# Layer-1 edge loop: one-hot matrices moved to bf16, with the gathered queries and running maxima each split into three bf16 parts

A Trainium2 kernel in raw Bass, reviewed for correctness before it was run.

## The reference

~~~python
import numpy as np
import jax
import jax.numpy as jnp
def _softmax(x, axis=-1):
    return jax.nn.softmax(x, axis=axis)
def _gelu(x):
    return jax.nn.gelu(x, approximate=True)
def _silu(x):
    return jax.nn.silu(x)
def _sigmoid(x):
    return jax.nn.sigmoid(x)
def _layernorm(x, axis=-1, eps=1e-05):
    m = jnp.mean(x, axis=axis, keepdims=True)
    v = jnp.var(x, axis=axis, keepdims=True)
    return (x - m) / jnp.sqrt(v + eps)
def _scatter_add(tgt, idx, src, axis=0):
    return tgt.at[idx].add(src)
def _segment_sum(src, seg, n):
    return jax.ops.segment_sum(src, seg, n)
kernel_name = 'mk_gnn_preln_d2_gnn_r16_19786e'
def setup_inputs(seed: int=0):
    np.random.seed(seed)
    _w = jnp.asarray
    def _rec_inputs():
        import jax
        import jax.numpy as jnp
        _gk = jax.random.key(seed)
        x = -0.0001978 + 0.9998 * jax.random.normal(jax.random.fold_in(_gk, 1), (6250, 128), jnp.float32)
        _s = jax.random.randint(jax.random.fold_in(_gk, 2), (100000,), 0, 6250, jnp.int32)
        _d = jax.random.randint(jax.random.fold_in(_gk, 3), (100000,), 0, 6250, jnp.int32)
        _loop = jnp.arange(6250, dtype=jnp.int32)
        src = jnp.concatenate([_s, _d, _loop])
        dst = jnp.concatenate([_d, _s, _loop])
        _o = jnp.argsort(dst, stable=True)
        src = src[_o]
        dst = dst[_o]
        return (x, src, dst)
    x, src, dst = _rec_inputs()
    def _L0_gnn_setup():
        import jax, jax.numpy as jnp
        import numpy as np
        N_NODES = 3125
        N_EDGES = 50000
        D_MODEL = 128
        N_HEAD = 8
        key = jax.random.key(seed)
        k_e, k_x, k_q, k_k, k_v = jax.random.split(key, 5)
        bound = float(np.sqrt(6.0 / (D_MODEL + D_MODEL)))
        return {'edge_index': jax.random.randint(k_e, (2, N_EDGES), 0, N_NODES, dtype=jnp.int64), 'embeds': jax.random.normal(k_x, (N_NODES, D_MODEL), dtype=jnp.float32), 'Wq': jax.random.uniform(k_q, (D_MODEL, D_MODEL), jnp.float32, -bound, bound), 'Wk': jax.random.uniform(k_k, (D_MODEL, D_MODEL), jnp.float32, -bound, bound), 'Wv': jax.random.uniform(k_v, (D_MODEL, D_MODEL), jnp.float32, -bound, bound), 'gamma': jnp.ones((D_MODEL,), jnp.float32), 'beta': jnp.zeros((D_MODEL,), jnp.float32), 'n_head': N_HEAD}
    _L0_gnn_all = _L0_gnn_setup()
    _L0_gnn_in = {k: v for k, v in _L0_gnn_all.items() if k in ('Wq', 'Wk', 'Wv', 'gamma', 'beta')}
    del _L0_gnn_all
    def _L1_gnn_setup():
        import jax, jax.numpy as jnp
        import numpy as np
        N_NODES = 2500
        N_EDGES = 40000
        D_FEAT = 128
        key = jax.random.key(seed)
        k1, k2, k3, k4 = jax.random.split(key, 4)
        x = jax.random.normal(k1, (N_NODES, D_FEAT), dtype=jnp.float32)
        beta = jax.random.uniform(k2, (1,), dtype=jnp.float32)
        row = jax.random.randint(k3, (N_EDGES,), 0, N_NODES)
        col = (row + 1 + jax.random.randint(k4, (N_EDGES,), 0, N_NODES - 1)) % N_NODES
        edge_index = jnp.stack([row, col]).astype(jnp.int64)
        return {'x': x, 'beta': beta, 'edge_index': edge_index}
    _L1_gnn_all = _L1_gnn_setup()
    _L1_gnn_in = {k: v for k, v in _L1_gnn_all.items() if k in ('beta',)}
    del _L1_gnn_all
    return {'x': x, 'src': src, 'dst': dst, 'L0_gnn_Wq': _L0_gnn_in['Wq'], 'L0_gnn_Wk': _L0_gnn_in['Wk'], 'L0_gnn_Wv': _L0_gnn_in['Wv'], 'L0_gnn_gamma': _L0_gnn_in['gamma'], 'L0_gnn_beta': _L0_gnn_in['beta'], 'L1_gnn_beta': _L1_gnn_in['beta']}
def reference(x, src, dst, L0_gnn_Wq, L0_gnn_Wk, L0_gnn_Wv, L0_gnn_gamma, L0_gnn_beta, L1_gnn_beta):
    import jax
    import jax.numpy as jnp
    def _L0_gnn_ref(edge_index, embeds, Wq, Wk, Wv, gamma, beta, n_head):
        import jax, jax.numpy as jnp
        import numpy as np
        N_NODES = 3125
        N_EDGES = 50000
        D_MODEL = 128
        N_HEAD = 8
        rows, cols = (edge_index[0], edge_index[1])
        nvar, d_model = embeds.shape
        evar = rows.shape[0]
        hd = d_model // n_head
        rowE = embeds[rows]
        colE = embeds[cols]
        qE = (rowE @ Wq).reshape(evar, n_head, hd)
        kE = (colE @ Wk).reshape(evar, n_head, hd)
        vE = (colE @ Wv).reshape(evar, n_head, hd)
        att = jnp.einsum('ehd,ehd->eh', qE, kE)
        att = jnp.clip(att, -10.0, 10.0)
        expAtt = jnp.exp(att)
        attNorm = jax.ops.segment_sum(expAtt, rows, num_segments=nvar)[rows]
        att = expAtt / (attNorm + 1e-08)
        resE = (att[..., None] * vE).reshape(evar, d_model)
        res = jax.ops.segment_sum(resE, rows, num_segments=nvar)
        res = res + embeds
        mean = jnp.mean(res, axis=-1, keepdims=True)
        var = jnp.mean(jnp.square(res - mean), axis=-1, keepdims=True)
        res = (res - mean) * jax.lax.rsqrt(var + 1e-06) * gamma + beta
        return res
    def _L1_gnn_ref(x, beta, edge_index):
        import jax, jax.numpy as jnp
        import numpy as np
        N_NODES = 2500
        N_EDGES = 40000
        D_FEAT = 128
        num_nodes = x.shape[0]
        row, col = (edge_index[0], edge_index[1])
        loop = jnp.arange(num_nodes, dtype=row.dtype)
        row = jnp.concatenate([row, loop])
        col = jnp.concatenate([col, loop])
        norm = jnp.linalg.norm(x, axis=1)
        alpha = jnp.sum(x[row] * x[col], axis=1) / (norm[row] * norm[col])
        alpha = alpha * beta[0]
        amax = jax.ops.segment_max(alpha, row, num_segments=num_nodes)
        alpha = jnp.exp(alpha - amax[row])
        denom = jax.ops.segment_sum(alpha, row, num_segments=num_nodes)
        alpha = alpha / denom[row]
        out = jax.ops.segment_sum(alpha[:, None] * x[col], row, num_segments=num_nodes)
        return out
    edge_index = jnp.stack([src, dst])
    h = jnp.maximum(_layernorm(x, axis=-1), 0.0)
    x = x + _L0_gnn_ref(edge_index, h, L0_gnn_Wq, L0_gnn_Wk, L0_gnn_Wv, L0_gnn_gamma, L0_gnn_beta, 8)
    h = jnp.maximum(_layernorm(x, axis=-1), 0.0)
    x = x + _L1_gnn_ref(h, L1_gnn_beta, edge_index)
    return x
_drawn_inputs = setup_inputs
def setup_inputs(seed=0):
    import zlib
    import numpy as np
    out = dict(_drawn_inputs(seed))
    spreads = {'L0_gnn_gamma': (1.0, 0.2), 'L0_gnn_beta': (0.0, 0.1)}
    factors = {}
    for name, (base, spread) in spreads.items():
        noise = np.random.default_rng([zlib.crc32(name.encode()), seed]).standard_normal(out[name].shape)
        drawn = base * np.exp(spread * noise) if base else spread * noise
        out[name] = jnp.asarray(drawn.astype(out[name].dtype))
    for name, factor in factors.items():
        out[name] = (out[name] * factor).astype(out[name].dtype)
    return out
~~~

## The kernel before

This version passed the check below.

Parts that the change does not touch are left out, as marked.

~~~python
import concourse.bass as bass
from concourse import mybir
from contextlib import ExitStack
P = 128
N = 6250
D = 128
HEADS = 8
HD = D // HEADS
E = 206250
NBLK = (N + P - 1) // P
NPAD = NBLK * P
NBUK = NBLK + 1
TAIL = N - (NBLK - 1) * P
LASTB = NBLK - 1
STEP = 10
CHUNK = 90
SPC = CHUNK // STEP
PLACED_AT, FLIP_AT, SIGN_AT, START_AT, STAGE_AT, ROWS_AT, ADDR_AT, HOT_AT, ROWI_AT = 3, 6, 1, 4, 8, 8, 8, 1, 13
CROW = CHUNK * NBUK // 9
NCHUNK = 18
COLS = NCHUNK * CHUNK
LASTROW = E - (P - 1) * COLS
PAD_SRC = P * NBLK
BATCH = 5
BATCHES = CHUNK // BATCH
BRING = 6
GT = 4
GE = GT * P
ROW = GT
CG = (P * CHUNK + NBUK * (ROW - 1) + ROW * P - 1) // (ROW * P)
ALL_ROWS = (E + NCHUNK * NBLK * (ROW - 1)) // ROW
GROUPS = (ALL_ROWS + NBLK * (P - 1)) // P
ROOM = GROUPS + NCHUNK * CG
NT = GT * GROUPS
PACK = 256
RING0 = 6
RING1 = 8
AW0 = D + HEADS
AW1 = D + 1
TW = D + 2
QKV_TILES = 4
f32 = mybir.dt.float32
bf16 = mybir.dt.bfloat16
i32 = mybir.dt.int32
ALU = mybir.AluOpType
ACT = mybir.ActivationFunctionType
AX_X = mybir.AxisListType.X
ds = bass.ds
def need(eng, semaphore, value):
    if isinstance(value, int) and value <= 0:
        return
    eng.wait_ge(semaphore, value)
class Chain:
    def __init__(self, eng, semaphore):
        self.eng, self.semaphore, self.count = eng, semaphore, 0
    def __call__(self, instruction):
        self.count += 1
        instruction.then_inc(self.semaphore, 1)
        self.eng.wait_ge(self.semaphore, self.count)
def over(ap, n):
    return ap.unsqueeze(2).broadcast_to((ap.shape[0], ap.shape[1], n))
def under(ap, n):
    return ap.unsqueeze(1).broadcast_to((ap.shape[0], n, ap.shape[1]))
def sort_and_project(nc, mem, dram, ins):
    src, dst, x, wq, wk, wv, gamma, beta, cos_beta = ins
    with ExitStack() as ctx:
        def sb(name, shape, dt=f32):
            return ctx.enter_context(nc.sbuf_tensor(name, shape, dt))
        def sem(name):
            return ctx.enter_context(nc.semaphore(name))
        iota, ident, x_sb, q_sb = mem["iota"], mem["ident"], mem["x"], mem["q"]
        h_sb = mem["h"][:, 0:NBLK * D].rearrange("p (t f) -> p t f", f=D)
        slots, loc_f, blkid, gb_sb, cb_sb = mem["slots"], mem["loc"], mem["blkid"], mem["gb"], mem["cb"]
        PS = mem["psum"]
        ends = sb("ends", [P, 2 * COLS], i32)
        src_i, dst_i = ends[:, 0:COLS], ends[:, COLS:2 * COLS]
        blk_b = sb("blk_b", [P, COLS], bf16)
        pk_f = sb("pk_f", [P, COLS])
        tri = sb("tri", [P, P])
        tri_b = sb("tri_b", [P, P], bf16)
        bidiag = sb("bidiag", [P, P])
        ones_b = sb("ones_b", [P, 1], bf16)
        ones_2 = sb("ones_2", [2, P], bf16)
        zeros_b = sb("zeros_b", [1, P], bf16)
        iota_g = sb("iota_g", [P, GROUPS])
        rho = sb("rho", [P, CG])
        keep = sb("keep", [P, 1])
        room = sb("room", [P, NCHUNK])
        by_bucket = sb("by_bucket", [P, 2 * COLS])
        cnt = by_bucket[:, 0:COLS]
        off = by_bucket[:, COLS:2 * COLS]
        start = by_bucket[:, 0:CG * P // 2].bitcast(bf16)
        offc = sb("offc", [P, NCHUNK * NBUK], i32)
        cnt_row = mem["acc"][0:1, 0:2 * CHUNK * NBUK].rearrange("p (r c) -> p r c", r=2)
        offrow = mem["acc"][0:2, 0:CHUNK * NBUK].bitcast(bf16).rearrange("p (r c) -> p r c", r=2)
        row_no = mem["h"][:, 0:CG * P]
        free = CG * P
        bucket_no = mem["h"][:, free:free + NBUK * CHUNK // 2].bitcast(bf16).rearrange("p (b c) -> p b c", c=CHUNK)
        free += NBUK * CHUNK // 2
        off_parts = mem["h"][:, free:free + NCHUNK * NBUK].bitcast(bf16).rearrange("p (h k) -> p h k", h=2)
        hot = q_sb.rearrange("p t f -> p (t f)").bitcast(bf16)[:, 0:2 * NBUK * CHUNK].rearrange(
            "p (r b c) -> p r b c", r=2, c=CHUNK)
        ranked = sb("ranked", [P, 2, NBUK * STEP])
# ... lines 104 to 224 left out
        def _(sp):
# ... lines 226 to 239 left out
            with sp.Fori(0, NCHUNK // 2) as t:
                for r in range(2):
                    sp.wait_ge(s_cntrow, 6 * t + 3 * r + 3)
                    sp.dma_start(dram["counts"][ds(2 * t + r, 1), :], cnt_row[:, r, :]).then_inc(s_cntd[r], 16)
            for r in range(2):
                sp.wait_ge(s_cntd[r], 16 * (NCHUNK // 2))
# ... lines 246 to 248 left out
            for part in range(2):
                sp.dma_start(dram["offs"][part].rearrange("(k c) b -> c k b", c=CHUNK),
                             off_parts[0:CHUNK, part, :].rearrange("c (k b) -> c k b", b=NBUK)).then_inc(s_offd, 16)
            sp.wait_ge(s_offd, 32)
            offs = dram["offs"].rearrange("h (k c) b -> h k (c b)", c=CHUNK)
            for r in range(2):
                sp.dma_start(offrow[:, r:r + 1, :], offs[:, r:r + 1, :]).then_inc(s_row[r], 16)
            with sp.Fori(1, NCHUNK // 2) as t:
                for r in range(2):
                    sp.wait_ge(s_rank, 2 * SPC * t - SPC * (1 - r))
                    sp.dma_start(offrow[:, r:r + 1, :], offs[:, ds(2 * t + r, 1), :]).then_inc(s_row[r], 16)
            for b in range(0, NBLK, QKV_TILES):
                n = min(QKV_TILES, NBLK - b)
# ... lines 262 to 270 left out
        def _(pool):
            nc.gpsimd.iota(iota[:, :], [[1, P]], base=0, channel_multiplier=0,
                           allow_small_or_imprecise_dtypes=True).then_inc(s_const, 1)
            nc.gpsimd.iota(iota_g[:, :], [[1, GROUPS]], base=0, channel_multiplier=0,
                           allow_small_or_imprecise_dtypes=True).then_inc(s_const, 1)
            nc.gpsimd.memset(ident[:, :], 0.0).then_inc(s_pool, 1)
            nc.gpsimd.memset(tri[:, :], 1.0).then_inc(s_pool, 1)
            nc.gpsimd.iota(bucket_no, [[1, NBUK], [0, CHUNK]], base=0, channel_multiplier=0,
                           allow_small_or_imprecise_dtypes=True).then_inc(s_const, 1)
            nc.gpsimd.iota(row_no, [[1, CG * P]], base=0, channel_multiplier=0,
                           allow_small_or_imprecise_dtypes=True).then_inc(s_const, 1)
            nc.gpsimd.memset(bidiag[:, :], 0.0).then_inc(s_pool, 1)
            nc.gpsimd.memset(keep[:, :], 1.0).then_inc(s_pool, 1)
            nc.gpsimd.iota(rho[:, :], [[P, CG]], base=0, channel_multiplier=1,
                           allow_small_or_imprecise_dtypes=True).then_inc(s_const, 1)
            nc.gpsimd.iota(room[:, :], [[CG * P, NCHUNK]], base=GROUPS * P, channel_multiplier=0,
                           allow_small_or_imprecise_dtypes=True).then_inc(s_pool, 1)
            pool.wait_ge(s_pool, 5)
            nc.gpsimd.affine_select(out=ident[:, :], in_=ident[:, :], compare_op=ALU.not_equal, fill=1.0,
# ... lines 290 to 315 left out
        def _(pe):
# ... lines 317 to 319 left out
            def count(t):
                for r in range(2):
                    pe.wait_ge(s_hot, 2 * t + r + 1)
                    for m in range(3):
# ... lines 324 to 326 left out
                        for i in range(3):
                            last = nc.tensor.matmul(cnt_ps[k][:, i, :], ones_b[:, :],
                                                    flat[:, (3 * m + i) * CROW:(3 * m + i + 1) * CROW],
                                                    start=True, stop=True)
                        last.then_inc(s_cnt, 1)
            count(0)
            with pe.Fori(1, NCHUNK // 2) as t:
                count(t)
            pe.wait_ge(s_gcount, 2)
            nc.tensor.matmul(base_ps, tri[0:NBUK, 0:NBUK], bk[0:NBUK, 1:2], start=True, stop=True)
            nc.tensor.matmul(first_ps, tri[0:NBUK, 0:NBUK], rows[0:NBUK, :], start=True, stop=True).then_inc(s_base, 1)
            pe.wait_ge(s_off, 1)
            for k in range(NCHUNK):
                last = nc.tensor.transpose(offT_ps[k // SPC][:, (k % SPC) * NBUK:(k % SPC + 1) * NBUK],
                                           off[0:NBUK, k * CHUNK:(k + 1) * CHUNK], ident[0:NBUK, 0:NBUK])
            last.then_inc(s_offT, 1)
            pe.wait_ge(s_delta, 1)
            nc.tensor.matmul(step_ps, bidiag[0:NBUK, 0:NBUK], delta[0:NBUK, :], start=True, stop=True).then_inc(s_step, 1)
            pe.wait_ge(s_ge, 1)
            nc.tensor.matmul(gid_ps, ones_b[0:NBLK, :], ge[0:NBLK, :], start=True, stop=True).then_inc(s_gid, 1)
            pe.wait_ge(s_offc, 1)
            def rank(t, r, m):
# ... lines 349 to 359 left out
                nc.tensor.matmul(rank_ps[k], ones_2[:, :], o.rearrange("p (c b) -> p b c", b=NBUK),
                                 start=False, stop=True).then_inc(s_rank, 1)
            def rows_of(t, r):
                ch = 2 * t + r
# ... lines 364 to 366 left out
                for g in range(CG):
                    last = nc.tensor.matmul(row_ps[:, 3 * g:3 * g + 3], start[0:NBUK, g * P:(g + 1) * P],
                                            step_b[0:NBUK, ds(ch, 1), :].rearrange("p o k -> p (o k)"),
                                            start=True, stop=True)
                last.then_inc(s_rows, 1)
            def flip(ch):
                pe.wait_ge(s_out, ch + 1)
                need(pe, s_stage, ch)
                nc.tensor.transpose(flip_ps, placed[:, :], ident[0:CG * ROW, 0:CG * ROW]).then_inc(s_flip, 1)
            def chunk(t, r):
                ch, following = 2 * t + r, after(t, r, 1)
                need(pe, s_out, ch - 1)
                nc.tensor.matmul(place_ps[r], zeros_b[:, 0:CG * ROW], zeros_b[:, :], start=True, stop=False)
                for b in range(BATCHES):
# ... lines 381 to 385 left out
                    for c in range(BATCH):
                        last = nc.tensor.matmul(place_ps[r], to_place[:, k, c, :], to_part[:, k, c, :],
                                                start=False, stop=False)
                    last.then_inc(s_used, 1)
                    if b == FLIP_AT and not (isinstance(ch, int) and ch == 0):
                        flip(ch - 1)
                    if following and b == ROWS_AT:
                        rows_of(*following)
                nc.tensor.matmul(place_ps[r], zeros_b[:, 0:CG * ROW], zeros_b[:, :],
                                 start=False, stop=True).then_inc(s_placed, 1)
            for m in range(SPC):
                rank(0, 0, m)
# ... lines 398 to 404 left out
            for i, b in enumerate(range(0, NBLK, QKV_TILES)):
                n = min(QKV_TILES, NBLK - b)
                need(pe, s_hTc, i)
                for k in range(n):
                    last = nc.tensor.transpose(hT_ps[:, k * P:(k + 1) * P], h_sb[:, b + k, :], ident[:, :])
                last.then_inc(s_hT, 1)
                pe.wait_ge(s_hTc, i + 1)
                for k in range(n):
                    need(pe, s_q, b + k + 1 - QKV_TILES)
                    need(pe, s_kv, b + k + 1 - QKV_TILES)
                    nc.tensor.matmul(qkv_ps[k], hT[:, k * P:(k + 1) * P], w_sb[:, :],
                                     start=True, stop=True).then_inc(s_qkv, 1)
        @block.scalar
        def _(act):
# ... lines 419 to 432 left out
            def sign_of(t, r):
                nc.scalar.activation(pk_now[:, r, :], pk_f[:, ds(CHUNK * (2 * t + r), CHUNK)],
                                     ACT.Copy).then_inc(s_pknow, 1)
                nc.scalar.activation(start[0:NBUK, :], row_no[0:NBUK, :], ACT.Sign,
                                     bias=edge[0:NBUK, ds(2 * t + r, 1)]).then_inc(s_sign, 1)
            def start_of(t, r):
                act.wait_ge(s_sign, 2 * t + r + 1)
# ... lines 440 to 448 left out
            def chunk(t, r):
                ch, following = 2 * t + r, after(t, r, 1)
                act.wait_ge(s_pknow, ch + 1)
                for b in range(BATCHES):
                    k, q = b % BRING, BATCHES * ch + b
                    act.wait_ge(s_equal, q + 1)
                    for c in range(BATCH):
                        last = nc.scalar.activation(to_place[:, k, c, :], to_place[:, k, c, :], ACT.Copy,
                                                    scale=pk_now[:, r, BATCH * b + c:BATCH * b + c + 1])
                    last.then_inc(s_onehot, 1)
                    if b == PLACED_AT and not (isinstance(ch, int) and ch == 0):
                        placed_out(ch - 1, 1 - r)
# ... lines 461 to 475 left out
            act.wait_ge(s_xc, 1)
            nc.scalar.activation(q_sb[:, :, :], h_sb[:, :, :], ACT.Square).then_inc(s_sq, 1)
            act.wait_ge(s_var, 1)
            nc.scalar.activation(stat[:, 2, :], stat[:, 1, :], ACT.Sqrt).then_inc(s_std, 1)
# ... lines 480 to 489 left out
        def _(dve):
# ... lines 491 to 520 left out
            B = slice(0, NBUK)
# ... lines 522 to 557 left out
            link(ts(part, offc[0:CHUNK, :], 255, None, ALU.bitwise_and))
            nc.vector.tensor_copy(off_parts[0:CHUNK, 1, :], part).then_inc(s_offc, 1)
            dve.wait_ge(s_off, 1)
            dve.wait_ge(s_step, 1)
# ... lines 562 to 579 left out
            def pick(t, r, m):
# ... lines 581 to 585 left out
                tt(ranked[:, k, :].rearrange("p (b c) -> p b c", c=STEP),
                   rank_ps[k].rearrange("p (b c) -> p b c", c=STEP),
                   hot[:, r, :, m * STEP:(m + 1) * STEP], ALU.mult).then_inc(s_ranked, 1)
            def total(t, r, m):
                k, q = (SPC * r + m) % 2, SPC * (2 * t + r) + m
# ... lines 591 to 656 left out
            link(nc.vector.tensor_scalar(stat[:, 0, :], stat[:, 0, :], 1.0 / D, None, ALU.mult))
            nc.vector.tensor_tensor(h_sb[:, :, :], x_sb[:, :, :], over(stat[:, 0, :], D), ALU.subtract).then_inc(s_xc, 1)
            dve.wait_ge(s_sq, 1)
            link(nc.vector.reduce_sum(stat[:, 1, :], q_sb[:, :, :], AX_X))
# ... lines 661 to 665 left out
            for b in range(NBLK):
                dve.wait_ge(s_qkv, b + 1)
                nc.vector.tensor_copy(q_sb[:, b, :], qkv_ps[b % QKV_TILES][:, 0:D]).then_inc(s_q, 1)
            dve.wait_ge(s_back, 16)
            link(nc.vector.tensor_scalar(loc_f[:, :].bitcast(i32), slots[:, :], PACK - 1, None, ALU.bitwise_and))
# ... lines 671 to 699 left out
def layer0_edges(nc, mem, dram):
    with ExitStack() as ctx:
        def sb(name, shape, dt=f32):
            return ctx.enter_context(nc.sbuf_tensor(name, shape, dt))
        def sem(name):
            return ctx.enter_context(nc.semaphore(name))
# ... lines 706 to 708 left out
        PS = mem["psum"]
        G = sb("kv_rows", [P, RING0, GT, 2 * D])
# ... lines 711 to 740 left out
        def _(act):
            def indices(g, u):
                if inside(g):
                    nc.scalar.copy(idx[:, u, :], slots[:, ds(GT * g, GT)]).then_inc(s_idx, 1)
            for g in range(RING0):
                indices(g, g)
            def step(i, u, t):
                if inside(i + 2):
                    act.wait_ge(s_T, i + 3)
                    need(act, s_q, i + 1)
                    nc.scalar.activation(hotT[:, u % 2, :], T_ps[u % 2], ACT.Copy).then_inc(s_hotT, 1)
                if inside(i):
                    act.wait_ge(s_clip, i + 1)
# ... lines 754 to 760 left out
        def _(pe):
            def step(i, u, t):
                if inside(i + 1):
# ... lines 764 to 766 left out
                    for j in range(GT):
                        last = nc.tensor.matmul(Q_ps[(u + 1) % 2][:, j * P:(j + 1) * P],
                                                hotT[:, (u + 1) % 2, j * P:(j + 1) * P],
                                                q_sb[:, ds(blk, 1), :].rearrange("p o f -> p (o f)"),
                                                start=True, stop=True)
                    last.then_inc(s_q, 1)
                if inside(i + 2):
                    pe.wait_ge(s_hot, i + 3)
                    need(pe, s_hotT, i + 1)
                    for j in range(GT):
                        last = nc.tensor.transpose(T_ps[u % 2][:, j * P:(j + 1) * P],
                                                   hot[:, (u + 2) % RING0, j * P:(j + 1) * P], ident[:, :])
                    last.then_inc(s_T, 1)
                if inside(i - 1):
                    pe.wait_ge(s_vx, i)
                    need(pe, s_acc, i - 2)
                    for j in range(GT):
                        last = nc.tensor.matmul(S_ps[(u + 1) % 2], hot[:, (u - 1) % RING0, j * P:(j + 1) * P],
                                                vx[:, (u + 1) % 2, j, :], start=(j == 0), stop=(j == GT - 1))
                    last.then_inc(s_sum, 1)
            walk(pe, step, RING0, drain=1)
        @block.vector
        def _(dve):
            nc.vector.memset(acc[:, :], 0.0).then_inc(s_zero, 1)
            dve.wait_ge(s_zero, 1)
            def step(i, u, t):
# ... lines 793 to 828 left out
def between_layers(nc, mem, dram):
    with ExitStack() as ctx:
        def sb(name, shape, dt=f32):
            return ctx.enter_context(nc.sbuf_tensor(name, shape, dt))
        def sem(name):
            return ctx.enter_context(nc.semaphore(name))
# ... lines 835 to 865 left out
        def _(dve):
            link = Chain(dve, s_v)
            tt, ts = nc.vector.tensor_tensor, nc.vector.tensor_scalar
            def normalise(src, centred, squares, n, eps):
                link(nc.vector.reduce_sum(mean[:, :], src, AX_X))
                link(ts(mean[:, :], mean[:, :], 1.0 / D, None, ALU.mult))
                tt(centred[:, :, :], src, over(mean[:, :], D), ALU.subtract).then_inc(s_centred, 1)
                dve.wait_ge(s_sq, n)
                link(nc.vector.reduce_sum(var[:, :], squares[:, :, :], AX_X))
# ... lines 875 to 880 left out
            link(tt(q_sb[:, :, :].rearrange(heads, d=HD), acc[:, :, 0:D].rearrange(heads, d=HD),
                    rden[:, :, :].unsqueeze(3).broadcast_to((P, NBLK, HEADS, HD)), ALU.mult))
            link(tt(q_sb[:, :, :], q_sb[:, :, :], h_sb[:, :, :], ALU.add))
            normalise(q_sb[:, :, :], q_sb, h_sb, 1, 1e-6)
            link(tt(q_sb[:, :, :], q_sb[:, :, :], over(rstd[:, :], D), ALU.mult))
            link(tt(q_sb[:, :, :], q_sb[:, :, :], under(gb[:, 0, :], NBLK), ALU.mult))
            link(tt(q_sb[:, :, :], q_sb[:, :, :], under(gb[:, 1, :], NBLK), ALU.add))
            link(tt(x_sb[:, :, :], x_sb[:, :, :], q_sb[:, :, :], ALU.add))
            normalise(x_sb[:, :, :], h_sb, q_sb, 2, 1e-5)
            link(tt(h_sb[:, :, :], h_sb[:, :, :], over(rstd[:, :], D), ALU.mult))
            nc.vector.memset(table[:, :, D:D + 1], 1.0)
            ts(table[:, :, 0:D], h_sb[:, :, :], 0.0, None, ALU.max).then_inc(s_centred, 1)
            dve.wait_ge(s_sq, 3)
            nc.vector.reduce_sum(var[:, :], q_sb[:, :, :], AX_X).then_inc(s_var, 1)
            dve.wait_ge(s_std, 3)
            link(ts(std[:, :], std[:, :], 1e-30, None, ALU.max))
            link(nc.vector.reciprocal(rstd[:, :], std[:, :]))
            nc.vector.tensor_copy(table[:, :, D + 1:TW], rstd[:, :].unsqueeze(2)).then_inc(s_tab, 1)
            link(ts(mean[:, :], rstd[:, :], cb[:, 0:1], None, ALU.mult))
            link(tt(q_sb[:, :, :], table[:, :, 0:D], over(mean[:, :], D), ALU.mult))
            link(ts(cb[:, 1:2], cb[:, 0:1], -1.0, None, ALU.mult))
            link(tt(cb[:, 2:3], cb[:, 0:1], cb[:, 1:2], ALU.max))
            link(ts(cb[:, 1:2], cb[:, 2:3], 1.01, 1e-3, ALU.mult, ALU.add))
            link(nc.vector.tensor_copy(sums[:, :, :], table[:, :, 0:AW1]))
            link(tt(var[:, :], var[:, :], rstd[:, :], ALU.mult))
            link(tt(var[:, :], var[:, :], mean[:, :], ALU.mult))
            link(ts(mem["top"][:, :], var[:, :], cb[:, 1:2], None, ALU.add))
def layer1_edges(nc, mem, dram):
    with ExitStack() as ctx:
        def sb(name, shape, dt=f32):
            return ctx.enter_context(nc.sbuf_tensor(name, shape, dt))
        def sem(name):
            return ctx.enter_context(nc.semaphore(name))
        iota, ident, q_sb = mem["iota"], mem["ident"], mem["q"]
        slots, loc_f, blkid, cb = mem["slots"], mem["loc"], mem["blkid"], mem["cb"]
        acc = mem["h"]
        PS = mem["psum"]
        G = sb("h_rows", [P, RING1, GT, TW])
        idx = sb("idx_ring1", [P, RING1, GT], i32)
        hot = sb("hot1", [P, RING1, GE])
        hotT = sb("hotT1", [P, RING1, GE])
        prod = sb("prod1", [P, GE])
        dots = sb("dots", [P, GT])
        cosb = sb("cosb", [P, GT])
        logit = sb("logit", [P, RING1, GT])
        hotl = sb("hotl", [P, 2, GE])
        hotw = sb("hotw", [P, 2, GE])
        gmax = sb("gmax", [P, 1])
        top = mem["top"]
        newtop = sb("newtop", [P, RING1])
        fall = sb("fall", [P, 2])
        corr = sb("corr", [P, RING1])
        below = sb("below", [P, 2, GT])
        wgt = sb("wgt", [P, 2, GT])
        T_ps = [PS[:, 512 * k:512 * k + GE] for k in (0, 1)]
        Q_ps = [PS[:, 512 * k:512 * k + GE] for k in (2, 3)]
        S_ps = [PS[:, 512 * k:512 * k + AW1] for k in (4, 5)]
        L_ps = PS[:, 512 * 6:512 * 6 + GE]
        E_ps = PS[:, 512 * 7:512 * 7 + GT]
        s_idx = sem("s_idx1")
        s_gat = [sem(f"s_gat1_{k}") for k in range(RING1)]
        s_go = sem("s_go1")
        s_hot = sem("s_hot1")
        s_T = sem("s_T1")
        s_hotT = sem("s_hotT1")
        s_q = sem("s_q1")
        s_prod = sem("s_prod1")
        s_dots = sem("s_dots")
        s_cosb = sem("s_cosb")
        s_logit = sem("s_logit")
        s_hotl = sem("s_hotl")
        s_L = sem("s_L")
        s_gmax = sem("s_gmax")
        s_newtop = sem("s_newtop")
        s_fall = sem("s_fall")
        s_top = sem("s_top")
        s_corr = sem("s_corr")
        s_E = sem("s_E")
        s_below = sem("s_below")
        s_wgt = sem("s_wgt")
        s_hotw = sem("s_hotw")
        s_sum = sem("s_sum1")
        s_acc = sem("s_acc1")
        block = ctx.enter_context(nc.Block())
        @block.gpsimd
        def _(pool):
            gather_groups(pool, RING1, dram["h1"], G, idx, s_idx, s_sum, s_gat, s_go)
        @block.scalar
        def _(act):
            def indices(g, u):
                if inside(g):
                    nc.scalar.copy(idx[:, u, :], slots[:, ds(GT * g, GT)]).then_inc(s_idx, 1)
            for g in range(RING1):
                indices(g, g)
            def scaled(out, u, scale):
                for j in range(GT):
                    last = nc.scalar.activation(out[:, j * P:(j + 1) * P], hot[:, u, j * P:(j + 1) * P],
                                                ACT.Copy, scale=scale[:, j:j + 1])
                return last
            def step(i, u, t):
                if inside(i - 1):
                    act.wait_ge(s_logit, i)
                    need(act, s_L, i - 2)
                    scaled(hotl[:, (u + 1) % 2, :], (u - 1) % RING1, logit[:, (u - 1) % RING1, :]).then_inc(s_hotl, 1)
                if inside(i + 2):
                    act.wait_ge(s_T, i + 3)
                    need(act, s_E, i + 3 - RING1)
                    nc.scalar.activation(hotT[:, (u + 2) % RING1, :], T_ps[u % 2], ACT.Copy).then_inc(s_hotT, 1)
                if inside(i - 2):
                    act.wait_ge(s_fall, i - 1)
                    need(act, s_acc, i - 1 - RING1)
                    w = (u - 2) % RING1
                    nc.scalar.activation(corr[:, w:w + 1], fall[:, u % 2:u % 2 + 1], ACT.Exp).then_inc(s_corr, 1)
                if inside(i - 3):
                    p = (u + 1) % 2
                    act.wait_ge(s_below, i - 2)
                    nc.scalar.activation(wgt[:, p, :], below[:, p, :], ACT.Exp).then_inc(s_wgt, 1)
                if inside(i):
                    act.wait_ge(s_prod, i + 1)
                    indices(i + RING1, u)
                if inside(i - 3):
                    act.wait_ge(s_wgt, i - 2)
                    need(act, s_sum, i - 4)
                    scaled(hotw[:, p, :], (u - 3) % RING1, wgt[:, p, :]).then_inc(s_hotw, 1)
            walk(act, step, RING1, drain=3, peel=2)
        @block.tensor
        def _(pe):
            def step(i, u, t):
                if inside(i + 1):
                    blk = block_of(pe, blkid, i + 1)
                    pe.wait_ge(s_hotT, i + 2)
                    need(pe, s_prod, i)
                    for j in range(GT):
                        last = nc.tensor.matmul(Q_ps[(u + 1) % 2][:, j * P:(j + 1) * P],
                                                hotT[:, (u + 1) % RING1, j * P:(j + 1) * P],
                                                q_sb[:, ds(blk, 1), :].rearrange("p o f -> p (o f)"),
                                                start=True, stop=True)
                    last.then_inc(s_q, 1)
                if inside(i - 1):
                    pe.wait_ge(s_hotl, i)
                    need(pe, s_gmax, i - 1)
                    for j in range(GT):
                        last = nc.tensor.transpose(L_ps[:, j * P:(j + 1) * P],
                                                   hotl[:, (u + 1) % 2, j * P:(j + 1) * P], ident[:, :])
                    last.then_inc(s_L, 1)
                if inside(i + 2):
                    pe.wait_ge(s_hot, i + 3)
                    need(pe, s_hotT, i + 1)
                    for j in range(GT):
                        last = nc.tensor.transpose(T_ps[u % 2][:, j * P:(j + 1) * P],
                                                   hot[:, (u + 2) % RING1, j * P:(j + 1) * P], ident[:, :])
                    last.then_inc(s_T, 1)
                if inside(i - 2):
                    pe.wait_ge(s_newtop, i - 1)
                    need(pe, s_below, i - 2)
                    for j in range(GT):
                        last = nc.tensor.matmul(E_ps[:, j:j + 1], hotT[:, (u - 2) % RING1, j * P:(j + 1) * P],
                                                newtop[:, (u - 2) % RING1:(u - 2) % RING1 + 1],
                                                start=True, stop=True)
                    last.then_inc(s_E, 1)
                if inside(i - 4):
                    pe.wait_ge(s_hotw, i - 3)
                    need(pe, s_acc, i - 5)
                    for j in range(GT):
                        last = nc.tensor.matmul(S_ps[u % 2], hotw[:, u % 2, j * P:(j + 1) * P],
                                                G[:, (u - 4) % RING1, j, 0:AW1],
                                                start=(j == 0), stop=(j == GT - 1))
                    last.then_inc(s_sum, 1)
            walk(pe, step, RING1, drain=4)
        @block.vector
        def _(dve):
            def step(i, u, t):
                if inside(i - 2):
                    blk = block_of(dve, blkid, i - 2)
                    w = (u - 2) % RING1
                    v = u % 2
                    old, new = top[:, ds(blk, 1)], newtop[:, w:w + 1]
                if inside(i + 2):
                    need(dve, s_hotw, i + 3 - RING1)
                    need(dve, s_T, i + 3 - RING1)
                    nc.vector.tensor_tensor(hot[:, (u + 2) % RING1, :].rearrange("p (j n) -> p j n", n=P),
                                            over(loc_f[:, ds(GT * (i + 2), GT)], P), under(iota[:, :], GT),
                                            ALU.is_equal).then_inc(s_hot, 1)
                if inside(i - 2):
                    dve.wait_ge(s_L, i - 1)
                    nc.vector.reduce_max(gmax[:, :], L_ps, AX_X).then_inc(s_gmax, 1)
                if inside(i):
                    dve.wait_ge(s_gat[u], 16 * GT * (t + 1))
                    dve.wait_ge(s_q, i + 1)
                    need(dve, s_dots, i)
                    nc.vector.tensor_tensor(prod[:, :].rearrange("p (j f) -> p j f", f=D),
                                            Q_ps[u % 2].rearrange("p (j f) -> p j f", f=D),
                                            G[:, u, :, 0:D], ALU.mult).then_inc(s_prod, 1)
                if inside(i - 2):
                    dve.wait_ge(s_gmax, i - 1)
                    need(dve, s_top, i - 2)
                    need(dve, s_E, i - 1 - RING1)
                    nc.vector.tensor_tensor(new, old, gmax[:, :], ALU.max).then_inc(s_newtop, 1)
                if inside(i):
                    dve.wait_ge(s_prod, i + 1)
                    need(dve, s_cosb, i)
                    nc.vector.reduce_sum(dots[:, :], prod[:, :].rearrange("p (j f) -> p j f", f=D),
                                         AX_X).then_inc(s_dots, 1)
                if inside(i - 2):
                    dve.wait_ge(s_newtop, i - 1)
                    need(dve, s_corr, i - 3)
                    nc.vector.tensor_tensor(fall[:, v:v + 1], old, new, ALU.subtract).then_inc(s_fall, 1)
                if inside(i - 3):
                    dve.wait_ge(s_E, i - 2)
                    need(dve, s_wgt, i - 4)
                    nc.vector.tensor_tensor(below[:, (u + 1) % 2, :], logit[:, (u - 3) % RING1, :], E_ps,
                                            ALU.subtract).then_inc(s_below, 1)
                if inside(i - 2):
                    dve.wait_ge(s_fall, i - 1)
                    nc.vector.tensor_tensor(old, old, new, ALU.max).then_inc(s_top, 1)
                if inside(i):
                    dve.wait_ge(s_dots, i + 1)
                    need(dve, s_logit, i)
                    nc.vector.tensor_tensor(cosb[:, :].unsqueeze(2), dots[:, :].unsqueeze(2), G[:, u, :, D + 1:TW],
                                            ALU.mult).then_inc(s_cosb, 1)
                if inside(i - 5):
                    blk5 = block_of(dve, blkid, i - 5)
                    dve.wait_ge(s_sum, i - 4)
                    dve.wait_ge(s_corr, i - 4)
                    need(dve, s_acc, i - 5)
                    rows = acc[:, ds(blk5 * AW1, AW1)]
                    w5 = (u - 5) % RING1
                    nc.vector.scalar_tensor_tensor(rows, rows, corr[:, w5:w5 + 1], S_ps[(u + 1) % 2],
                                                   ALU.mult, ALU.add).then_inc(s_acc, 1)
                if inside(i):
                    dve.wait_ge(s_cosb, i + 1)
                    need(dve, s_hotl, i + 1 - RING1)
                    nc.vector.tensor_scalar(logit[:, u, :], cosb[:, :], cb[:, 1:2], None,
                                            ALU.add).then_inc(s_logit, 1)
            walk(dve, step, RING1, drain=5, peel=2)
def finish(nc, mem, out):
    with ExitStack() as ctx:
        den = ctx.enter_context(nc.sbuf_tensor("den", [P, NBLK], f32))
        s_v = ctx.enter_context(nc.semaphore("s_v2"))
        s_res = ctx.enter_context(nc.semaphore("s_res"))
        s_out = ctx.enter_context(nc.semaphore("s_out"))
# ... lines 1122 to 1126 left out
        def _(dve):
# ... lines 1128 to 1130 left out
            for a, b in ((0, half), (half, NBLK)):
                link(nc.vector.tensor_tensor(q_sb[:, a:b, :], acc[:, a:b, 0:D], over(den[:, a:b], D), ALU.mult))
                nc.vector.tensor_tensor(q_sb[:, a:b, :], q_sb[:, a:b, :], x_sb[:, a:b, :], ALU.add).then_inc(s_res, 1)
        @block.sync
        def _(sp):
            sp.wait_ge(s_res, 1)
            sp.dma_start(out[0:half * P, :].rearrange("(t p) f -> p t f", p=P), q_sb[:, 0:half, :]).then_inc(s_out, 16)
            sp.wait_ge(s_res, 2)
            sp.dma_start(out[half * P:LASTB * P, :].rearrange("(t p) f -> p t f", p=P),
                         q_sb[:, half:LASTB, :]).then_inc(s_out, 16)
            sp.dma_start(out[LASTB * P:N, :], q_sb[0:TAIL, LASTB, :]).then_inc(s_out, 16)
            sp.wait_ge(s_out, 48)
_INS = ["x", "src", "dst", "L0_gnn_Wq", "L0_gnn_Wk", "L0_gnn_Wv", "L0_gnn_gamma", "L0_gnn_beta", "L1_gnn_beta"]
def program(nc, x, src, dst, wq, wk, wv, gamma, beta, cos_beta, out):
    dram = {
        "sorted": nc.dram_tensor("sorted_edges", (P * ROOM, ROW), i32).ap(),
        "counts": nc.dram_tensor("column_counts", (NCHUNK, NBUK * CHUNK), f32).ap(),
        "offs": nc.dram_tensor("column_offsets", (2, COLS, NBUK), bf16).ap(),
        "kv": nc.dram_tensor("kv_table", (NPAD, 2 * D), f32).ap(),
        "h1": nc.dram_tensor("h1_table", (NPAD, TW), f32).ap(),
    }
    with ExitStack() as ctx:
        def sb(name, shape, dt=f32):
            return ctx.enter_context(nc.sbuf_tensor(name, shape, dt))
        mem = {
# ... lines 1156 to 1167 left out
            "psum": ctx.enter_context(nc.psum_tensor("psum", [P, 4096], f32)),
# ... lines 1169 to 1174 left out
def kernel(**inputs):
# ... lines 1176 to 1180 left out
    for name in _INS:
        a = np.ascontiguousarray(inputs[name])
        arrays[f"in_{name}"] = a
        args.append(nc.dram_tensor(f"in_{name}", a.shape, mybir.dt.from_np(a.dtype), kind="ExternalInput").ap())
    args.append(nc.dram_tensor("out_0", (N, D), f32, kind="ExternalOutput").ap())
# ... lines 1186 to 1188 left out
~~~

## The change

The one-hot matrices of the second layer hold only 0 and 1, so they are kept in bf16, transposed in bf16 and used as bf16 matmul weights instead of fp32. To keep fp32 accuracy, each value they select is split by truncation into three bf16 parts: the upper half of the word, the upper half of the remainder, and what is left. Three accumulating matmuls put the value together again in PSUM. The query parts are prepared once before the loop, using the free layer-0 accumulator for the remainder, and the parts of the new maximum are made in each trip.

~~~diff
--- before.py
+++ after.py
@@ -60,8 +60,13 @@
 def over(ap, n):
     return ap.unsqueeze(2).broadcast_to((ap.shape[0], ap.shape[1], n))
 def under(ap, n):
     return ap.unsqueeze(1).broadcast_to((ap.shape[0], n, ap.shape[1]))
+def upper(ap):
+    halves = ap.bitcast(bf16)
+    if len(ap.shape) == 2:
+        return halves.rearrange("p (a two) -> p a two", two=2)[:, :, 1]
+    return halves.rearrange("p t (a two) -> p t a two", two=2)[:, :, :, 1]
 def sort_and_project(nc, mem, dram, ins):
     src, dst, x, wq, wk, wv, gamma, beta, cos_beta = ins
     with ExitStack() as ctx:
         def sb(name, shape, dt=f32):
@@ -916,10 +921,13 @@
         acc = mem["h"]
         PS = mem["psum"]
         G = sb("h_rows", [P, RING1, GT, TW])
         idx = sb("idx_ring1", [P, RING1, GT], i32)
-        hot = sb("hot1", [P, RING1, GE])
-        hotT = sb("hotT1", [P, RING1, GE])
+        hot = sb("hot1", [P, RING1, GE], bf16)
+        ident_b = sb("ident_b", [P, P], bf16)
+        hotT = sb("hotT1", [P, RING1, GE], bf16)
+        left = mem["acc"][:, 0:NBLK * D].rearrange("p (t f) -> p t f", f=D)
+        q_parts = [upper(q_sb), upper(left), sb("q_lo", [P, NBLK, D], bf16)]
         prod = sb("prod1", [P, GE])
         dots = sb("dots", [P, GT])
         cosb = sb("cosb", [P, GT])
         logit = sb("logit", [P, RING1, GT])
@@ -927,20 +935,26 @@
         hotw = sb("hotw", [P, 2, GE])
         gmax = sb("gmax", [P, 1])
         top = mem["top"]
         newtop = sb("newtop", [P, RING1])
+        top_left = sb("top_left", [P, RING1])
+        top_parts = [upper(newtop), upper(top_left), sb("top_lo", [P, RING1], bf16)]
         fall = sb("fall", [P, 2])
         corr = sb("corr", [P, RING1])
         below = sb("below", [P, 2, GT])
         wgt = sb("wgt", [P, 2, GT])
-        T_ps = [PS[:, 512 * k:512 * k + GE] for k in (0, 1)]
+        T_ps = [PS[:, 512 * k:512 * k + GE // 2].bitcast(bf16) for k in (0, 1)]
         Q_ps = [PS[:, 512 * k:512 * k + GE] for k in (2, 3)]
         S_ps = [PS[:, 512 * k:512 * k + AW1] for k in (4, 5)]
         L_ps = PS[:, 512 * 6:512 * 6 + GE]
         E_ps = PS[:, 512 * 7:512 * 7 + GT]
         s_idx = sem("s_idx1")
         s_gat = [sem(f"s_gat1_{k}") for k in range(RING1)]
         s_go = sem("s_go1")
+        s_identb = sem("s_identb")
+        s_qleft = sem("s_qleft")
+        s_qparts = sem("s_qparts")
+        s_topparts = sem("s_topparts")
         s_hot = sem("s_hot1")
         s_T = sem("s_T1")
         s_hotT = sem("s_hotT1")
         s_q = sem("s_q1")
@@ -1004,18 +1018,21 @@
                     scaled(hotw[:, p, :], (u - 3) % RING1, wgt[:, p, :]).then_inc(s_hotw, 1)
             walk(act, step, RING1, drain=3, peel=2)
         @block.tensor
         def _(pe):
+            pe.wait_ge(s_identb, 1)
+            pe.wait_ge(s_qparts, 1)
             def step(i, u, t):
                 if inside(i + 1):
                     blk = block_of(pe, blkid, i + 1)
                     pe.wait_ge(s_hotT, i + 2)
                     need(pe, s_prod, i)
                     for j in range(GT):
-                        last = nc.tensor.matmul(Q_ps[(u + 1) % 2][:, j * P:(j + 1) * P],
-                                                hotT[:, (u + 1) % RING1, j * P:(j + 1) * P],
-                                                q_sb[:, ds(blk, 1), :].rearrange("p o f -> p (o f)"),
-                                                start=True, stop=True)
+                        for k, part in enumerate(q_parts):
+                            last = nc.tensor.matmul(Q_ps[(u + 1) % 2][:, j * P:(j + 1) * P],
+                                                    hotT[:, (u + 1) % RING1, j * P:(j + 1) * P],
+                                                    part[:, ds(blk, 1), :].rearrange("p o f -> p (o f)"),
+                                                    start=(k == 0), stop=(k == 2))
                     last.then_inc(s_q, 1)
                 if inside(i - 1):
                     pe.wait_ge(s_hotl, i)
                     need(pe, s_gmax, i - 1)
@@ -1027,17 +1044,19 @@
                     pe.wait_ge(s_hot, i + 3)
                     need(pe, s_hotT, i + 1)
                     for j in range(GT):
                         last = nc.tensor.transpose(T_ps[u % 2][:, j * P:(j + 1) * P],
-                                                   hot[:, (u + 2) % RING1, j * P:(j + 1) * P], ident[:, :])
+                                                   hot[:, (u + 2) % RING1, j * P:(j + 1) * P], ident_b[:, :])
                     last.then_inc(s_T, 1)
                 if inside(i - 2):
                     pe.wait_ge(s_newtop, i - 1)
+                    pe.wait_ge(s_topparts, 2 * i - 2)
                     need(pe, s_below, i - 2)
                     for j in range(GT):
-                        last = nc.tensor.matmul(E_ps[:, j:j + 1], hotT[:, (u - 2) % RING1, j * P:(j + 1) * P],
-                                                newtop[:, (u - 2) % RING1:(u - 2) % RING1 + 1],
-                                                start=True, stop=True)
+                        for k, part in enumerate(top_parts):
+                            last = nc.tensor.matmul(E_ps[:, j:j + 1], hotT[:, (u - 2) % RING1, j * P:(j + 1) * P],
+                                                    part[:, (u - 2) % RING1:(u - 2) % RING1 + 1],
+                                                    start=(k == 0), stop=(k == 2))
                     last.then_inc(s_E, 1)
                 if inside(i - 4):
                     pe.wait_ge(s_hotw, i - 3)
                     need(pe, s_acc, i - 5)
@@ -1048,8 +1067,12 @@
                     last.then_inc(s_sum, 1)
             walk(pe, step, RING1, drain=4)
         @block.vector
         def _(dve):
+            nc.vector.tensor_copy(ident_b[:, :], ident[:, :]).then_inc(s_identb, 1)
+            nc.vector.tensor_tensor(left[:, :, :], q_sb[:, :, :], q_parts[0], ALU.subtract).then_inc(s_qleft, 1)
+            dve.wait_ge(s_qleft, 1)
+            nc.vector.tensor_tensor(q_parts[2][:, :, :], left[:, :, :], q_parts[1], ALU.subtract).then_inc(s_qparts, 1)
             def step(i, u, t):
                 if inside(i - 2):
                     blk = block_of(dve, blkid, i - 2)
                     w = (u - 2) % RING1
@@ -1075,14 +1098,21 @@
                     dve.wait_ge(s_gmax, i - 1)
                     need(dve, s_top, i - 2)
                     need(dve, s_E, i - 1 - RING1)
                     nc.vector.tensor_tensor(new, old, gmax[:, :], ALU.max).then_inc(s_newtop, 1)
+                if inside(i - 2):
+                    dve.wait_ge(s_newtop, i - 1)
+                    nc.vector.tensor_tensor(top_left[:, w:w + 1], new, top_parts[0][:, w:w + 1],
+                                            ALU.subtract).then_inc(s_topparts, 1)
                 if inside(i):
                     dve.wait_ge(s_prod, i + 1)
                     need(dve, s_cosb, i)
                     nc.vector.reduce_sum(dots[:, :], prod[:, :].rearrange("p (j f) -> p j f", f=D),
                                          AX_X).then_inc(s_dots, 1)
                 if inside(i - 2):
+                    dve.wait_ge(s_topparts, 2 * i - 3)
+                    nc.vector.tensor_tensor(top_parts[2][:, w:w + 1], top_left[:, w:w + 1], top_parts[1][:, w:w + 1],
+                                            ALU.subtract).then_inc(s_topparts, 1)
                     dve.wait_ge(s_newtop, i - 1)
                     need(dve, s_corr, i - 3)
                     nc.vector.tensor_tensor(fall[:, v:v + 1], old, new, ALU.subtract).then_inc(s_fall, 1)
                 if inside(i - 3):
~~~

## The check

The check is the build for the chip, then a run in the instruction-level simulator with its race detector on. The run must end, and the outputs must be finite and agree with the reference within bounds. The ways it can end:

A. it passes
B. a data race: two accesses to the same memory (SBUF, PSUM or DRAM) that nothing orders, a PSUM bank conflict among them
C. a semaphore race: a wait that different increments can meet, or an increment or clear that is not ordered with a wait and can change what the wait sees
D. deadlock or hang: instructions wait on each other for ever, whether the build finds the cycle, the simulator stops, or the run times out
E. NaN or inf turns up in an output or on the way
F. wrong values: finite, but they differ from the reference by more than the check allows
G. a read of memory that was never written or still holds another tile's data, or an access out of bounds
H. the build refuses the kernel: no space, an operand or instruction that the hardware rules do not allow, or a check of the builder such as low-precision accumulation
I. the chip stops the program with an error

## The review, before the run

**Split numerics.** An fp32 significand has 24 bits. `upper(...)` takes element 1 of each bf16 pair, the high half on a little-endian word, so it truncates to 8 bits. `left = q - hi` is exact with at most 16 bits. `upper(left)` takes 8 of those, and the last subtraction leaves at most 8, which bf16 holds exactly. A one-hot row selects a single node, and hi+mid and then +lo are exact in fp32 PSUM. `Q_ps` and `E_ps` should keep their fp32 values. Safe.

**PSUM groups.** Each `j` runs k=0,1,2 with `start=(k == 0), stop=(k == 2)` before the next `j` starts. The Trainium skill's PSUM page says a starting matmul clears written-bits over the whole bank but leaves the data. Finished columns therefore survive, and k=1,2 add only on columns just set. No other group enters banks 2, 3 or 7 in between. Safe.

**bf16 transpose.** `T_ps` is 256 fp32 words viewed as 512 bf16, equal to `GE`. Input, `ident_b` and output are all bf16. The same page says such transposes write aligned pairs. Each output starts at `j*P`, a multiple of 256 bytes, and has even length. Bank reuse is still held by `need(pe, s_hotT, i + 1)`. Safe.

**s_topparts counts.** Group g=i-2 adds two. Before trip i the count is 2i-4. The first increment gives 2i-3, matching `dve.wait_ge(s_topparts, 2 * i - 3)`; the second gives 2i-2, matching `pe.wait_ge(s_topparts, 2 * i - 2)`. At i=2 the waits are 1 and 2. All increments come from the in-order Vector queue. About 456 groups give a final count near 912, below the 3648 that `s_gat` reaches.

**Ring reuse of newtop, top_left and top_lo.** Column `w` was last read by PE in E of group i-10. `need(dve, s_E, i - 1 - RING1)` asks for i-9 completed E groups, which is exact, and it precedes all three writes. Reads of `new` and `top_left` on the same engine follow waits on `s_newtop` and `s_topparts`, as the skill's Vector engine page requires for read-after-write.

**Setup before the loop.** `left` is written, `s_qleft` is waited on, and `q_lo` is written with `s_qparts`. PE waits for `s_identb` and `s_qparts` before `walk`. `q_sb` has no writer in this block.

**Reuse of mem["acc"].** `left` needs 49·128 = 6272 columns; the sort phase already slices 2·90·50 = 9000. Layer 1 accumulates in `mem["h"]`, so `acc` is free. If the layer-1 table lives there, its store must have landed before this block, because the gathers read `dram["h1"]`. The lines that wait for it are not shown.

**Deadlock.** The new DVE waits are on DVE's own earlier instructions. E in PE trip i-1 needs topparts from DVE trip i-1, and DVE waits for that E only in trip i, at `below`. No cycle.

**Dtypes.** Both Q and E matmuls are bf16 by bf16. `hotl`, `hotw`, `G` and `ident` stay fp32 together. ScalarE reads bf16 `hot` and writes fp32, exact for 0 and 1.

**Space.** `hot` and `hotT` save 16384 bytes per partition. `q_lo` costs 12544, `ident_b` 256 and the small tensors about 48. Net use falls.

**Uninitialised reads.** Every `q_sb`, `left` and `q_lo` element is written before PE starts, and only the current column of the top parts is read.

**Least trusted place.** `upper(q_sb)` and `upper(newtop)` call `bitcast` on a tensor handle. Visible code calls it only on slices or after `rearrange`, although `q_sb.rearrange` on the handle does work. The stride-2 view with `ds(blk, 1)` then merges `(o f)` with steps 256 and 2, and 128·2 = 256 fits. Three dynamic addresses per trip instead of one add some register pressure on PE.

Chances: A 0.83, B 0.04, C 0.02, D 0.02, E 0.01, F 0.02, G 0.01, H 0.05, I 0.00.

Forecast: A

## The result

The version passed the check.

## Which parts matter

Each of these was run through the same check:

- the change without its part at lines 1014 to 1031 (from `last = nc.tensor.matmul(Q_ps[(u + 1) % 2][:, j * P:(j + 1) * P],`) of the kernel before: was refused by the build ("AssertionError: matmul: lhsT has dtype dt.bfloat16 and rhs dt.float32; when either input is float32 or float32r both must have the same dtype (the compiler back end fails NEFF generation with NCC_IBIR034 "Mixing of 32-bit and non-32-bit Matmult inputs not supported"); tensor_copy one operand into a tile of the other's dtype /   line 1020, in layer1_edges: @block.tensor /   line 1067, in _: walk(pe, step, RING1, drain=4)")
- the change without its part at lines 1035 to 1052 (from `need(pe, s_below, i - 2)`) of the kernel before: was refused by the build ("AssertionError: matmul: lhsT has dtype dt.bfloat16 and rhs dt.float32; when either input is float32 or float32r both must have the same dtype (the compiler back end fails NEFF generation with NCC_IBIR034 "Mixing of 32-bit and non-32-bit Matmult inputs not supported"); tensor_copy one operand into a tile of the other's dtype /   line 1020, in layer1_edges: @block.tensor /   line 1066, in _: walk(pe, step, RING1, drain=4)")

## Why

**Matching dtypes.** `hot` and `hotT` become bf16, so both matmuls that use `hotT` as the stationary operand can no longer take fp32 data. The part left out in the first run (lines 1014 to 1031) holds the new Q matmul and also the transpose's change to `ident_b`; the part left out in the second (lines 1035 to 1052) holds the new E matmul and also the Vector set-up. Both builds were refused with "lhsT has dtype dt.bfloat16 and rhs dt.float32". In the second run the E matmul is the one PE instruction left that pairs bf16 with fp32; the first run does not by itself tell the Q matmul from the transpose. The full version replaces both moving operands by `q_parts` and `top_parts`. The remaining fp32 matmuls (`hotw` with `G`) and the fp32 transpose of `hotl` keep fp32 on both sides.

**The values.** A bf16 `hotT` would lose accuracy only if the data beside it were rounded. `upper` takes the high half-word, which leaves 8 significant bits. `left = q - hi` is exact with at most 16 bits, the second part takes 8 of them, and the last subtraction leaves at most 8, which bf16 holds. A column of `hotT` holds at most one 1, so each PSUM element is hi + mid + lo of one value, or zero. Every partial sum fits fp32.

**PSUM groups.** For each `j` the three parts run back to back with `start=(k == 0), stop=(k == 2)`. The Trainium skill's PSUM page says that a starting matmul clears written-bits over the bank but not data, so finished columns survive. The two later parts find the bits of their own columns set. Putting `k` outside `j` with the same flags would let each later start in the k=0 pass clear the bits of earlier columns, and their second part would then overwrite the first (not run).

**The running maximum.** Group g = i - 2 increments `s_topparts` twice. After the first the count is 2g + 1, which is `dve.wait_ge(s_topparts, 2 * i - 3)`. After the second it is 2g + 2, which is `pe.wait_ge(s_topparts, 2 * i - 2)`. A PE wait one lower would let the first E read `top_parts[2]` while it is being written (not run). The old wait on `s_newtop` covers only the first part.

**Ring reuse.** On PE, column `w` was last read by E of group i - 10, the (i - 9)th E group. `need(dve, s_E, i - 1 - RING1)` asks for exactly i - 9, and in DVE order it stands before the writes of `new`, `top_left` and `top_parts[2]`. One old wait therefore covers E's reads of all three buffers.

**No cycle.** In DVE's trip the `top_parts[2]` write stands after `prod` and `dots` and before `below`. E in PE's trip of the same number also waits for `dots`. `prod` of group i needs Q of group i, which PE issued one trip earlier. `dots` waits on `s_prod` and on a `s_cosb` increment of DVE's preceding trip. `below` waits for E only one trip later.

**Set-up.** `left` is written before `dve.wait_ge(s_qleft, 1)` and read after it. PE waits for `s_identb` and `s_qparts` before `walk`. Both transpose operands and `T_ps` are bf16, and `GE // 2` words viewed as bf16 give the 512 elements the copy expects.

**Not settled.** The lines that order earlier uses of `mem["acc"]` before `left` are left out. The passing run with the race detector on is the evidence there. No run shows whether bf16 makes the kernel faster, or how close the output stands to its bound.

## On a chip

The pass says nothing about time: the change issues three matmuls where there was one, against the fast weight load that the skill's TensorE page describes for 128 weights in a dtype other than fp32, and only a profile would tell the balance. The chip measurements on that page are of other kernels; nothing shown measures this one.

## The review in hindsight

The forecast of A was right. The steps that decided it were the operand pairing, "Both Q and E matmuls are bf16 by bf16", since the two refused builds show that bf16 beside fp32 is not accepted, and the counts 2i-3 and 2i-2 for `s_topparts`, worked out against the increments. The ring count i-9 was also done with numbers and closes the reuse of three buffers against E at once.

The place it trusted least, `bitcast` on a tensor handle in `upper(q_sb)` and `upper(newtop)`, was no problem: the build accepted it. One small gap is in the deadlock step. It says the new DVE waits are on DVE's own instructions, but does not say that E stands behind `dots` of the same trip; tracing the waits of `dots` was needed to close that fully.

## What to carry to other kernels

When a matmul's stationary operand changes to bf16, find every matmul that uses it and change the other side too: the build refuses fp32 beside bf16, as both runs with a part left out showed. When one matmul becomes several accumulating ones into a shared bank, keep each column group's parts together, because a starting matmul clears written-bits over the whole bank. When a value gains derived buffers, recount the consumer's wait against the last derived write and check that the old reuse wait stands before every new write.
